# A change to a kernel

A Trainium2 kernel in raw Bass. Each change is traced through the code before it is run; then its result is given, and at the end why.

## The inputs

From the reference program:

~~~python
kernel_name = 'mk_xattn_ffn_d1_seqx_r8_06e3af'
~~~

The reference program's inputs, by name, type and shape:

~~~text
x: float32 [16, 64, 512]
ctx_4096: float32 [16, 64, 512]
L0_xattn_Wq: float32 [512, 512]
L0_xattn_bq: float32 [512]
L0_xattn_Wk: float32 [512, 512]
L0_xattn_bk: float32 [512]
L0_ffn_gate_w: float32 [16, 512]
L0_ffn_w_gate_up: float32 [16, 256, 512]
L0_ffn_w_down: float32 [16, 512, 128]
L0_ffn_shared_w_gate_up: float32 [1024, 512]
L0_ffn_shared_w_down: float32 [512, 512]
~~~

## The kernel

This version passes the check below. Parts that the changes do not touch are left out, as marked.

~~~python
from contextlib import ExitStack
import concourse.bass as bass
from concourse import mybir
F32 = mybir.dt.float32
F32R = mybir.dt.float32r
BF16 = mybir.dt.bfloat16
I32 = mybir.dt.int32
U32 = mybir.dt.uint32
ALU = mybir.AluOpType
ACT = mybir.ActivationFunctionType
AX = mybir.AxisListType
P = 128
def xattn_moe(nc, x, ctx_t, ctx_n, wq_t, wk_t, bq, bk, gate_t, moe_gu_t, moe_dn_t, sh_gu_t, sh_dn_t, out):
    _, NT, D = x.shape
    T = NT * P
    C = D // P
    SEQ = 64
    NE = gate_t.shape[2]
    TOPK = 2
    FE = moe_dn_t.shape[0]
    SC = sh_dn_t.shape[1]
    HALF = NT // 2
    HW = HALF * P
    NS = T * TOPK // P + NE - 1
    SCALE = float(D) ** -0.5
    EPS = 1e-5
    xn_dram = nc.dram_tensor("xn_dram", (T, D), F32, kind="Internal").ap()
    y_dram = nc.dram_tensor("y_dram", (NS * P, D), F32, kind="Internal").ap()
    with ExitStack() as ctx:
        def sb(name, shape, dt=F32):
            return ctx.enter_context(nc.sbuf_tensor(name, shape, dt))
        def sem(name):
            return ctx.enter_context(nc.semaphore(name))
        bank = [ctx.enter_context(nc.psum_tensor(f"bank{i}", [P, 512], F32)) for i in range(8)]
        KB = 1024
        base = (nc.sbuf_base + 63) // 64 * 64
        ctx.enter_context(nc.sbuf_tensor("fence", [P, (base - nc.sbuf_base + 192 * KB) // 4 + 8], F32))
        def at(name, kb, shape, dt=F32):
            return nc.alloc_sbuf_tensor_at(name, shape, dt, offset=base + int(kb * KB))
        GUW = C * 2 * FE
# ... lines 41 to 48 left out
        wq_raw = at("wq_raw", 72, [P, C, D])
        sh_raw = at("sh_raw", 64, [P, SC, 2, C, P])
        wkT = at("wkT", 96, [P, 2, C, D], F32R)
        ctx_raw = [at(f"ctx_raw{h}", 112 + 8 * h, [P, C, HW]) for h in range(2)]
        sh_gu = [at(f"sh_gu{i}", 96 + 16 * i, [P, SC, 2, C, P], F32R) for i in range(2)]
        lgT = at("lgT", 0, [NE, 2, HW])
        sh_dn = at("sh_dn", 128, [P, SC, D])
        sh_dn2 = [at("sh_dn_hi", 120, [P, SC, D], F32R), at("sh_dn_lo", 128, [P, SC, D], F32R)]
        xs = at("xs", 136, [P, NT, D])
        xn = at("xn", 152, [P, NT, D])
        xT = [at("xT0", 80, [P, 2, C, HW], F32R), at("xT1", 168, [P, 2, C, HW], F32R)]
        NG = 4
        grow = [at(f"grow{i}", 152 + 2 * i, [P, D]) for i in range(NG)]
        rowhot = [at(f"rowhot{n}", 152 + n / 4, [P, P], BF16) for n in range(NT * TOPK)]
        slothot = at("slothot", 156, [P, NT * TOPK, 2, 32], BF16)
        past = at("past", 158, [1, 32, NE])
        wsp = [at(f"wsp{i}", 96 + 8 * i, [P, 2, C, 2 * FE], F32R) for i in range(2)]
        gT = [at(f"gT{i}", 112 + 4 * i, [P, 2, C, P], F32R) for i in range(2)]
        sg = [at(f"sg{i}", 168 + i / 2, [P, FE]) for i in range(2)]
        hh = [at(f"hh{i}", 169 + i / 2, [P, FE]) for i in range(2)]
        hT = [at(f"hT{i}", 170 + i / 2, [P, P]) for i in range(2)]
        ys = [at(f"ys{i}", 172 + 2 * i, [P, D]) for i in range(2)]
        hsT = [at("hsT0", 184, [P, SC, HW]), at("hsT1", 160, [P, SC, HW])]
        hsT_lo = [at("hsT_lo0", 184, [P, SC, HW], F32R), at("hsT_lo1", 160, [P, SC, HW], F32R)]
        hsT_hi = [at(f"hsT_hi{t}", (176, 96)[t // HALF] + 2 * (t % HALF), [P, SC, P], F32R) for t in range(NT)]
        NB = 8
        gback = [at(f"gback{i}", (152, 104)[i // NG] + 2 * (i % NG), [P, D]) for i in range(NB)]
        gate = sb("gate", [P, C, NE])
        gate2 = [sb(f"gate2{i}", [P, C, NE], F32R) for i in range(2)]
        bqs = sb("bqs", [P, C])
        bks = sb("bks", [P, C])
        ident = sb("ident", [P, P])
        before = sb("before", [P, P], BF16)
        ones = sb("ones", [P, P], BF16)
        iota_f = sb("iota_f", [P, P])
        tile_no = sb("tile_no", [P, NT])
        tile_row = sb("tile_row", [P, 1])
# ... lines 86 to 92 left out
        E = [hsT[0][:, h, :].rearrange("p (t k) -> p t k", t=HALF) for h in range(2)]
        ET = hsT[0][:, 2, :].rearrange("p (t k) -> p t k", t=HALF)
# ... lines 95 to 97 left out
        silu_s = [sb(f"silu_s{i}", [P, HW]) for i in range(2)]
# ... lines 99 to 119 left out
        slot_i = sb("slot_i", [P, NT, TOPK], I32)
        slot_f = sb("slot_f", [P, NT, TOPK])
        inrow = sb("inrow", [P, NT, TOPK])
        last_e = sb("last_e", [1, NE])
        slot_e = sb("slot_e", [1, 32])
        slot_exp = sb("slot_exp", [1, 32], I32)
        src_tile = sb("src_tile", [P, 32])
        src_rows = sb("src_rows", [P, 32], U32)
        ld = {n: sem(f"ld_{n}") for n in (
            "small", "key0", "key1", "key2", "key3", "ctx1", "x0", "x1", "wq", "ctxN", "shgu", "shdn", "dn0", "dn1", "gu0", "gu1", "gu2", "gu3")}
        split_hi = {n: sem(f"hi_{n}") for n in ("wk", "ctx1", "wq", "shgu", "gate")}
        split_lo = {n: sem(f"lo_{n}") for n in ("wk", "ctx1", "wq", "shgu", "gate")}
        const_step = sem("const_step")
        const_ready = sem("const_ready")
        dve_step = sem("dve_step")
        zeroed = sem("zeroed")
        var_ready = sem("var_ready")
        rstd_ready = sem("rstd_ready")
        xn_ready = sem("xn_ready")
        xn_stored = sem("xn_stored")
        proj_done = sem("proj_done")
        proj_out = sem("proj_out")
        ring_done = sem("ring_done")
        ring_hi = sem("ring_hi")
        ring_out = sem("ring_out")
# ... lines 145 to 157 left out
        up_done = sem("up_done")
# ... lines 159 to 162 left out
        exp_table = sem("exp_table")
# ... lines 164 to 167 left out
        rows_ready = sem("rows_ready")
        gathered = [sem(f"gathered{i}") for i in range(NG)]
        turned = sem("turned")
        w_hi = sem("w_hi")
# ... lines 172 to 178 left out
        hT_out = sem("hT_out")
        y_done = sem("y_done")
        y_out = sem("y_out")
        y_stored = [sem(f"y_stored{i}") for i in range(2)]
        back = [sem(f"back{i}") for i in range(NB)]
        back_used = sem("back_used")
        dn_hi = sem("dn_hi")
        dn_lo = sem("dn_lo")
        hs_hi = sem("hs_hi")
        hs_lo = [sem(f"hs_lo{h}") for h in range(2)]
        stored = sem("stored")
        LOOP0 = 4
        LOOPN = (NS - 1 - LOOP0) // NG
        def slot_steps(eng, step):
            for s in range(LOOP0):
                step(s, s)
            with eng.Fori(0, LOOPN) as i:
                for u in range(NG):
                    step(NG * i + (LOOP0 + u), LOOP0 + u)
            for s in range(LOOP0 + NG * LOOPN, NS):
                step(s, s)
        def ge(eng, s, value):
            if not isinstance(value, int) or value > 0:
                eng.wait_ge(s, value)
        def expert_of(eng, s):
            src = slot_exp[0:1, s:s + 1] if isinstance(s, int) else slot_exp[0:1, bass.ds(s, 1)]
            return eng.value_load(src, min_val=0, max_val=NE - 1)
        def raw_gu(e, a):
            return moe_gu[:, bass.ds(e * GUW + a * 2 * FE, 4 * FE)].rearrange("p (c i) -> p c i", c=2)
        RING = [4, 5] * 6 + [4, 5, 0, 1] + [4, 5] * 2 + [4, 5, 6, 7] + [4, 5] * 4
        def ring_before(m):
            return max((k + 1 for k in range(m) if RING[k] == RING[m]), default=0)
        block = ctx.enter_context(nc.Block())
        @block.sync
        def _(sp):
            def load(name, dst, src):
                sp.dma_start(dst, src).then_inc(ld[name], 16)
            for c in range(C):
                load(f"key{c}", wk_raw[:, c], wk_t[:, c])
            load("x0", xs[:, 0:HALF, :], x[:, 0:HALF, :])
            load("small", bqs[:], bq)
            load("small", bks[:], bk)
            load("small", gate[:], gate_t)
            load("ctx1", ctx_raw[1][:], ctx_t[:, :, HW:T])
            load("wq", wq_raw[:], wq_t)
            load("x1", xs[:, HALF:NT, :], x[:, HALF:NT, :])
            load("ctxN", ctxN[:], ctx_n)
            load("shdn", sh_dn[:], sh_dn_t)
            sp.wait_ge(proj_done, 4)
            sp.wait_ge(split_lo["wk"], 1)
            sp.wait_ge(split_lo["wq"], 1)
            load("shgu", sh_raw[:], sh_gu_t)
            gu_flat = moe_gu_t.rearrange("p e c i -> p (e c i)")
            dn_flat = moe_dn_t.rearrange("p e d -> p (e d)")
            sp.wait_ge(proj_done, 16)
            load("gu3", moe_gu[:, 12288:16384], gu_flat[:, 12288:16384])
            sp.wait_ge(split_lo["shgu"], 2)
            load("dn0", moe_dn[:, 0:4096], dn_flat[:, 0:4096])
            sp.wait_ge(score_done, 2)
            load("gu1", moe_gu[:, 4096:8192], gu_flat[:, 4096:8192])
            load("gu2", moe_gu[:, 8192:12288], gu_flat[:, 8192:12288])
            for h in range(2):
                sp.wait_ge(xn_ready, NT + HALF * (h + 1))
                sp.dma_start(xn_dram[h * HW:(h + 1) * HW, :].rearrange("(t p) d -> p t d", p=P),
                             xn[:, h * HALF:(h + 1) * HALF, :]).then_inc(xn_stored, 16)
            def store(s, m):
                sp.wait_ge(y_out, s + 1)
                dst = y_dram[bass.ds(s * P, P), :] if not isinstance(s, int) else y_dram[s * P:(s + 1) * P, :]
                sp.dma_start(dst, ys[m % 2][:]).then_inc(y_stored[m % 2], 16)
            sp.wait_ge(logit_done, 2)
            load("gu0", moe_gu[:, 0:4096], gu_flat[:, 0:4096])
            sp.wait_ge(up_done, SC)
            load("dn1", moe_dn[:, 4096:8192], dn_flat[:, 4096:8192])
            slot_steps(sp, store)
            for t in range(NT):
                sp.wait_ge(back_used, TOPK * (t + 1))
                sp.dma_start(out[:, t, :], xs[:, t, :]).then_inc(stored, 16)
            sp.wait_ge(stored, 16 * NT)
        @block.gpsimd
        def _(pool):
            steps = [0]
            def then(ins):
                steps[0] += 1
                ins.then_inc(const_step, 1)
                pool.wait_ge(const_step, steps[0])
            nc.gpsimd.memset(neg_half[:], -0.5).then_inc(const_ready, 1)
            then(nc.gpsimd.memset(ident[:], 0.0))
# ... lines 266 to 270 left out
            def rsqrt(n):
                a = 2 * (n % HALF)
                b = a + 2
                pool.wait_ge(var_ready, n + 1)
                nc.gpsimd.tensor_tensor(out=rstd[:, a:b], in0=vareps[:, a:b], in1=neg_half[:, a:b],
                                        op=ALU.pow).then_inc(rstd_ready, 1)
            pool.wait_ge(const_ready, 3)
            def lo_of(name, n, lo, raw, hi):
                pool.wait_ge(split_hi[name], n)
                nc.gpsimd.tensor_tensor(out=lo, in0=raw, in1=hi.bitcast(F32), op=ALU.subtract).then_inc(split_lo[name], 1)
            rsqrt(0)
# ... lines 282 to 287 left out
            nc.gpsimd.affine_select(out=before[:], in_=before[:], compare_op=ALU.is_gt, fill=0.0, base=0,
                                    pattern=[[1, P]], channel_multiplier=-1).then_inc(const_ready, 1)
            nc.gpsimd.iota(iota_f[:], pattern=[[1, P]], base=0, channel_multiplier=0,
                           allow_small_or_imprecise_dtypes=True).then_inc(const_ready, 1)
            nc.gpsimd.iota(tile_no[:], pattern=[[1, NT]], base=0, channel_multiplier=0,
                           allow_small_or_imprecise_dtypes=True).then_inc(const_ready, 1)
            nc.gpsimd.iota(tile_row[:], pattern=[[0, 1]], base=0, channel_multiplier=1,
                           allow_small_or_imprecise_dtypes=True).then_inc(const_ready, 1)
            nc.gpsimd.iota(steps128[:], pattern=[[P, 8]], base=0, channel_multiplier=0,
                           allow_small_or_imprecise_dtypes=True).then_inc(const_ready, 1)
            then(nc.gpsimd.memset(lower_e[:], 1.0))
            nc.gpsimd.affine_select(out=lower_e[:], in_=lower_e[:], compare_op=ALU.is_gt, fill=0.0, base=0,
                                    pattern=[[1, NE], [-1, NE]], channel_multiplier=0).then_inc(const_ready, 1)
            for i in range(2):
                lo_of("shgu", i + 1, sh_gu[1][:, 2 * i:2 * i + 2], sh_raw[:, 2 * i:2 * i + 2], sh_gu[0][:, 2 * i:2 * i + 2])
            for n in range(HALF, 2 * HALF):
                rsqrt(n)
            pool.wait_ge(src_ready, 1)
            pool.wait_ge(xn_stored, 32)
            for s in range(NS):
                ge(pool, turned, s - NG + 1)
                nc.gpsimd.indirect_dma_start(
                    out=grow[s % NG][:], out_offset=None, in_=xn_dram,
                    in_offset=bass.IndirectOffsetOnAxis(ap=src_rows[:, s:s + 1], axis=0),
                ).then_inc(gathered[s % NG], 16)
                if NG <= s < NG + SC:
                    c = s - NG
                    pool.wait_ge(dn_hi, c + 1)
                    nc.gpsimd.tensor_tensor(out=sh_dn2[1][:, c], in0=sh_dn[:, c], in1=sh_dn2[0][:, c].bitcast(F32),
                                            op=ALU.subtract).then_inc(dn_lo, 1)
            for t in range(HALF):
                pool.wait_ge(hs_hi, t + 1)
                r = slice(t * P, (t + 1) * P)
                nc.gpsimd.tensor_tensor(out=hsT_lo[0][:, :, r], in0=hsT[0][:, :, r], in1=hsT_hi[t][:].bitcast(F32),
                                        op=ALU.subtract).then_inc(hs_lo[0], 1)
            pool.wait_ge(turned, NS)
            pool.wait_ge(y_stored[0], 16 * ((NS + 1) // 2))
            pool.wait_ge(y_stored[1], 16 * (NS // 2))
            pool.wait_ge(rows_ready, 1)
            for n in range(NT * TOPK):
                t, k = n // TOPK, n % TOPK
                ge(pool, back_used, n - NB + 1)
                nc.gpsimd.indirect_dma_start(
                    out=gback[n % NB][:], out_offset=None, in_=y_dram,
                    in_offset=bass.IndirectOffsetOnAxis(ap=rows_u[:, t, k:k + 1], axis=0),
                ).then_inc(back[n % NB], 16)
        @block.tensor
        def _(pe):
            def mm(o, w, m, start, stop):
                return nc.tensor.matmul(o, w, m, start=start, stop=stop)
            def mm3(o, w, m, start, stop):
                mm(o, w(0), m(0), start, False)
                mm(o, w(0), m(1), False, False)
                return mm(o, w(1), m(0), False, stop)
            def project_raw():
                for c in range(C):
                    pe.wait_ge(ld[f"key{c}"], 32)
                    for o in range(C):
                        last = mm(bank[o][:], wk_raw[:, c, o * P:(o + 1) * P], ctx_raw[0][:, c, :], c == 0, c == C - 1)
                        if c == C - 1:
                            last.then_inc(proj_done, 1)
            def project(n, w, mov, o):
                pe.wait_ge(proj_out, n - 3)
                for c in range(C):
                    last = mm3(bank[n % 4][:], lambda i: w[:, i, c, o * P:(o + 1) * P], lambda i: mov[:, i, c, :],
                               c == 0, c == C - 1)
                last.then_inc(proj_done, 1)
            def ring(m):
                ge(pe, ring_out, ring_before(m))
                return bank[RING[m]]
            def turn_xn(m, h, xn_before, js):
                for j in js:
                    t = h * HALF + j
                    pe.wait_ge(xn_ready, xn_before + t + 1)
                    b = ring(m + j)
                    for c in range(C):
                        last = nc.tensor.transpose(b[:, c * P:(c + 1) * P], xn[:, t, c * P:(c + 1) * P], ident[:])
                    last.then_inc(ring_done, 1)
            def scores(h, js):
                pe.wait_ge(proj_out, 12 + 4 * h)
                if h:
                    pe.wait_ge(shifted, 1)
                for j in js:
                    a = (h * HALF + j) * P
                    for c in range(C):
                        last = mm(bank[6][:, j * P:(j + 1) * P], qT[:, c, a:a + P], kT[:, c, a:a + P],
                                  c == 0, c == C - 1)
                if HALF - 1 in js:
                    last.then_inc(score_done, 1)
            def turn_exp(h):
                pe.wait_ge(exp_done, h + 1)
                if h:
                    pe.wait_ge(et_out, 1)
                for j in range(HALF):
                    last = nc.tensor.transpose(bank[7][:, j * P:(j + 1) * P], E[h][:, j, :], ident[:])
                last.then_inc(et_done, 1)
            def attend(m, h, js):
                pe.wait_ge(et_out, h + 1)
                pe.wait_ge(ld["ctxN"], 16)
                for j in js:
                    b = ring(m + j)
                    mm(b[:], ET[:, j, :], ctxN[:, h * HALF + j, :], True, True).then_inc(ring_done, 1)
            def shared(h, j, g):
                n = h * SC + j
                if n >= 2:
                    pe.wait_ge(pair_out, n - 1)
                for c in range(C):
                    last = mm3(bank[2 * (n % 2) + g][:], lambda i: sh_gu[i][:, j, g, c, :],
                               lambda i: xT[h][:, i, c, :], c == 0, c == C - 1)
                last.then_inc((gate_done, up_done)[g], 1)
            def logits(h):
                for c in range(C):
                    last = mm3(bank[7 - h][0:NE, :], lambda i: gate2[i][:, c, :], lambda i: xT[h][:, i, c, :],
                               c == 0, c == C - 1)
                last.then_inc(logitT_done, 1)
            def turn_logits(h):
                pe.wait_ge(logitT_out, h + 1)
                for j in range(HALF):
                    t = h * HALF + j
                    last = nc.tensor.transpose(bank[7][:, t * NE:(t + 1) * NE], lgT[:, h, j * P:(j + 1) * P],
                                               ident[0:NE, 0:NE])
                last.then_inc(logit_done, 1)
            def shared_down(t):
                if t < HALF:
                    pe.wait_ge(hs_lo[0], t + 1)
                else:
                    pe.wait_ge(hs_lo[1], t - HALF + 1)
                b = ring(24 + t)
                r = slice(t % HALF * P, (t % HALF + 1) * P)
                hs = (hsT_hi[t], hsT_lo[t // HALF][:, :, r])
                for c in range(SC):
                    last = mm3(b[:], lambda i: hs[i][:, c, :], lambda i: sh_dn2[i][:, c, :], c == 0, c == SC - 1)
                last.then_inc(ring_done, 1)
            project_raw()
            pe.wait_ge(const_ready, 2)
            turn_xn(0, 0, 0, (0, 1))
            pe.wait_ge(split_lo["wk"], 1)
            pe.wait_ge(split_lo["ctx1"], 1)
            project(4, wkT, ctx1T, 0)
            turn_xn(0, 0, 0, (2, 3))
            for o in range(1, C):
                project(4 + o, wkT, ctx1T, o)
            pe.wait_ge(split_lo["wq"], 1)
            pe.wait_ge(ring_out, 4)
            project(8, wqT, xT[0], 0)
# ... lines 433 to 461 left out
            turn_xn(20, 1, NT, range(HALF))
            shared(0, 2, 0)
            pe.wait_ge(ring_out, 24)
            logits(1)
            turn_logits(0)
            shared(0, 2, 1)
            turn_logits(1)
            shared(0, 3, 0)
            shared(0, 3, 1)
            shared(1, 0, 0)
            pe.wait_ge(picked_ready, 1)
            pe.wait_ge(const_ready, 9)
            W = NT * NE
            pk = picked[:].rearrange("p t e -> p (t e)")
            mm(bank[7][:, 0:W], before[:], pk, True, False)
            for d in range(1, NT):
                mm(bank[7][:, d * NE:W], ones[:], pk[:, 0:W - d * NE], False, d == NT - 1)
            for t in range(NT):
                last = mm(bank[6][:, 256:256 + NE], ones[:], picked[:, t, :], t == 0, t == NT - 1)
            last.then_inc(count_done, 1)
            shared(1, 0, 1)
            shared(1, 1, 0)
            shared(1, 1, 1)
            pe.wait_ge(slothot_ready, 2)
            for n in range(NT * TOPK):
                pe.wait_ge(rowhot_ready, n + 1)
                last = mm(bank[7][:, 256:320], rowhot[n][:], slothot[:, n].rearrange("p a s -> p (a s)"), n == 0,
                          n == NT * TOPK - 1)
            last.then_inc(map_done, 1)
            shared(1, 2, 0)
            shared(1, 2, 1)
            pe.wait_ge(exp_table, 1)
            for n in ("dn0", "dn1", "gu0", "gu1", "gu2", "gu3"):
                pe.wait_ge(ld[n], 16)
            def turn(s, m):
                g = m % NG
                pe.wait_ge(gathered[g], 16 * ((s - g) // NG + 1) if isinstance(s, int) else loop_turn(s, m))
                ge(pe, gT_out, s - 1)
                b = bank[4 + m % 2]
                for c in range(C):
                    last = nc.tensor.transpose(b[:, c * P:(c + 1) * P], grow[g][:, c * P:(c + 1) * P], ident[:])
                last.then_inc(turned, 1)
            def gate_up(s, m, chunks):
                if 0 in chunks:
                    pe.wait_ge(gT_out, s + 1)
                    ge(pe, h_ready, s - 1)
                pe.wait_ge(w_lo, 2 * s + (1 if 0 in chunks else 2))
                for c in chunks:
                    last = mm3(bank[m % 2][:, 0:2 * FE], lambda i: gT[m % 2][:, i, c, :],
                               lambda i: wsp[m % 2][:, i, c, :], c == 0, c == C - 1)
                if C - 1 in chunks:
                    last.then_inc(gu_done, 1)
            def turn_h(s, m):
                if isinstance(s, int) and s == 0:
                    pe.wait_ge(pair_out, 2 * SC)
                pe.wait_ge(h_ready, s + 1)
                ge(pe, hT_out, s - 1)
                nc.tensor.transpose(bank[2 + m % 2][:, 0:P], hh[m % 2][:], ident[:]).then_inc(h_turned, 1)
            def down(s, m, e):
                pe.wait_ge(hT_out, s + 1)
                ge(pe, y_out, s - 1)
                mm(bank[6 + m % 2][:], hT[m % 2][:], moe_dn[:, bass.ds(e * D, D)], True, True).then_inc(y_done, 1)
            counter = [None]
            def loop_turn(s, m):
                return 16 * counter[0] + 16 * (m // NG + 1)
            def step(s, m):
                more = not (isinstance(s, int) and s + 1 >= NS)
                if m:
                    e = expert_of(pe, s - 1)
                if more:
                    turn(s + 1, m + 1)
                gate_up(s, m, (0, 1))
                if m:
                    turn_h(s - 1, m - 1)
                gate_up(s, m, (2, 3))
                if m:
                    down(s - 1, m - 1, e)
            turn(0, 0)
            shared(1, 3, 0)
            shared(1, 3, 1)
            pe.wait_ge(pair_out, 2 * SC - 1)
            for s in range(LOOP0):
                step(s, s)
            with pe.Fori(0, LOOPN) as i:
                counter[0] = i
                for u in range(NG):
                    step(NG * i + (LOOP0 + u), LOOP0 + u)
            for s in range(LOOP0 + NG * LOOPN, NS):
                step(s, s)
            turn_h(NS - 1, NS - 1)
            down(NS - 1, NS - 1, expert_of(pe, NS - 1))
            pe.wait_ge(dn_lo, SC)
            for t in range(NT):
                shared_down(t)
        @block.scalar
        def _(act):
            for c in range(C):
                act.dma_start(ctx_raw[0][:, c], ctx_t[:, c, 0:HW]).then_inc(ld[f"key{c}"], 16)
            def proj_evac(n, dst, bias, h, o):
                if n == 0:
                    act.wait_ge(ld["small"], 48)
                act.wait_ge(proj_done, n + 1)
                nc.scalar.activation(dst[:, o, h * HW:(h + 1) * HW], bank[n % 4][:], ACT.Identity,
                                     bias=bias[:, o:o + 1]).then_inc(proj_out, 1)
            def hi_of(name, hi, raw):
                if name != "wk":
                    act.wait_ge(ld[name], 16)
                nc.scalar.copy(hi, raw).then_inc(split_hi[name], 1)
            def xT_hi(m, h, js):
                for j in js:
                    act.wait_ge(ring_done, m + j + 1)
                    nc.scalar.copy(xT[h][:, 0, :, j * P:(j + 1) * P],
                                   bank[RING[m + j]][:].rearrange("p (c t) -> p c t", c=C)).then_inc(ring_hi, 1)
            def softmax_exp(h):
                act.wait_ge(shifted, h + 1)
                for b in range(2):
                    r = slice(b * SEQ, (b + 1) * SEQ)
                    last = nc.scalar.activation(E[h][r, :, r], E[h][r, :, r], ACT.Exp, scale=SCALE)
                    if b == 0:
                        last.then_inc(exp_half, 1)
                last.then_inc(exp_done, 1)
            def et_evac(h):
                act.wait_ge(et_done, h + 1)
                if h:
                    act.wait_ge(ring_done, 12)
                nc.scalar.copy(ET, bank[7][:].rearrange("p (t k) -> p t k", t=HALF)).then_inc(et_out, 1)
            def pair_silu_step(n):
                act.wait_ge(gate_done, n + 1)
                if n >= 2:
                    act.wait_ge(pair_out, n - 1)
                nc.scalar.activation(silu_s[n % 2][:], bank[2 * (n % 2)][:], ACT.Silu).then_inc(pair_silu, 1)
            for c in range(C):
                act.wait_ge(ld[f"key{c}"], 32)
# ... lines 595 to 626 left out
            def logitT_evac(h):
                act.wait_ge(logitT_done, h + 1)
                if h == 0:
                    act.wait_ge(ring_done, 20)
                nc.scalar.copy(lgT[:, h, :], bank[7 - h][0:NE, :]).then_inc(logitT_out, 1)
            logitT_evac(0)
# ... lines 633 to 637 left out
            nc.scalar.activation(prob[:], prob[:], ACT.Exp).then_inc(rexp, 1)
            for n in range(3, 2 * SC - 1):
                pair_silu_step(n)
            act.wait_ge(exp_table, 1)
            for n in ("gu0", "gu1", "gu2", "gu3"):
                act.wait_ge(ld[n], 16)
            act.wait_ge(up_done, 2 * SC - 2)
            def weights_hi(s, m, e):
                ge(act, gu_done, s - 1)
                nc.scalar.copy(wsp[m % 2][:, 0], moe_gu[:, bass.ds(e * GUW, GUW)].rearrange("p (c i) -> p c i", c=C))\
                    .then_inc(w_hi, 1)
            def tokens_hi(s, m):
                act.wait_ge(turned, s + 1)
                ge(act, gu_done, s - 1)
                nc.scalar.copy(gT[m % 2][:, 0], bank[4 + m % 2][:].rearrange("p (c t) -> p c t", c=C))\
                    .then_inc(gT_hi, 1)
            counter = [None]
            def out_y(s, m):
                act.wait_ge(y_done, s + 1)
                if isinstance(s, int):
                    ge(act, y_stored[m % 2], 16 * (s // 2))
                else:
                    act.wait_ge(y_stored[m % 2], 32 * counter[0] + 16 * (m // 2))
                nc.scalar.copy(ys[m % 2][:], bank[6 + m % 2][:]).then_inc(y_out, 1)
            def down_hi(c):
                nc.scalar.copy(sh_dn2[0][:, c], sh_dn[:, c]).then_inc(dn_hi, 1)
            def inner_hi(t):
                r = slice(t % HALF * P, (t % HALF + 1) * P)
                nc.scalar.copy(hsT_hi[t][:], hsT[t // HALF][:, :, r]).then_inc(hs_hi, 1)
            def step(s, m):
                if m >= 2:
                    out_y(s - 2, m - 2)
                if not (isinstance(s, int) and s + 1 >= NS):
                    tokens_hi(s + 1, m + 1)
                if not (isinstance(s, int) and s + 2 >= NS):
                    e = expert_of(act, s + 2)
                act.wait_ge(gu_done, s + 1)
                ge(act, h_ready, s - 1)
                nc.scalar.activation(sg[m % 2][:], bank[m % 2][:, 0:FE], ACT.Silu).then_inc(silu_done, 1)
                if not (isinstance(s, int) and s + 2 >= NS):
                    weights_hi(s + 2, m + 2, e)
                if isinstance(s, int):
                    if s == 0:
                        act.wait_ge(ld["shdn"], 16)
                    if s < SC:
                        down_hi(s)
                    if s == NS - 2:
                        act.wait_ge(pair_out, 2 * SC)
                    if s >= NS - 2:
                        for t in range(2):
                            inner_hi(2 * (s - NS + 2) + t)
            weights_hi(0, 0, expert_of(act, 0))
            tokens_hi(0, 0)
            pair_silu_step(2 * SC - 1)
            act.wait_ge(up_done, 2 * SC)
            weights_hi(1, 1, expert_of(act, 1))
            for s in range(LOOP0):
                step(s, s)
            with act.Fori(0, LOOPN) as i:
                counter[0] = i
                for u in range(NG):
                    step(NG * i + (LOOP0 + u), LOOP0 + u)
            for s in range(LOOP0 + NG * LOOPN, NS):
                step(s, s)
            out_y(NS - 2, NS - 2)
            out_y(NS - 1, NS - 1)
            for t in range(HALF, NT):
                inner_hi(t)
        @block.vector
        def _(dve):
            steps = [0]
            def then(ins):
                steps[0] += 1
                ins.then_inc(dve_step, 1)
                dve.wait_ge(dve_step, steps[0])
            def bn(t):
                then(nc.vector.bn_stats(stats[:, t, :], xs[:, t, :]))
                then(nc.vector.bn_aggr(meanvar[:, t, :], stats[:, t, :]))
            def var(a, b):
                nc.vector.tensor_scalar(vareps[:, a:b], meanvar[:, a:b, 1], EPS, None, ALU.add).then_inc(var_ready, 1)
            def lo_of(name, lo, raw, hi):
                dve.wait_ge(split_hi[name], 1)
                nc.vector.tensor_tensor(lo, raw, hi.bitcast(F32), ALU.subtract).then_inc(split_lo[name], 1)
            def normalise(layer, h):
                for t in range(h * HALF, (h + 1) * HALF):
                    if t % 2 == 0:
                        dve.wait_ge(rstd_ready, layer * HALF + t // 2 + 1)
                    nc.vector.tensor_scalar(xn[:, t, :], xs[:, t, :], meanvar[:, t, 0:1], rstd[:, t:t + 1],
                                            ALU.subtract, ALU.mult).then_inc(xn_ready, 1)
            def xT_lo(m, h, js):
                for j in js:
                    dve.wait_ge(ring_hi, hi_count(m, j))
                    nc.vector.tensor_tensor(xT[h][:, 1, :, j * P:(j + 1) * P],
                                            bank[RING[m + j]][:].rearrange("p (c t) -> p c t", c=C),
                                            xT[h][:, 0, :, j * P:(j + 1) * P].bitcast(F32), ALU.subtract)\
                        .then_inc(ring_out, 1)
            def hi_count(m, j):
                return {0: 0, 4: 4, 12: 8, 20: 12}[m] + j + 1
# ... lines 736 to 749 left out
            def softmax_sum(h):
                dve.wait_ge(exp_done, h + 1)
                dve.wait_ge(exp_half, h + 1)
                a, b = h * HALF, (h + 1) * HALF
                then(nc.vector.tensor_reduce(ssum[:, a:b], E[h], AX.X, ALU.add))
                then(nc.vector.reciprocal(rsum[:, a:b], ssum[:, a:b]))
            def residual(m, h, js):
                for j in js:
                    t = h * HALF + j
                    dve.wait_ge(ring_done, m + j + 1)
                    nc.vector.scalar_tensor_tensor(out=xs[:, t, :], in0=bank[RING[m + j]][:],
                                                   scalar=rsum[:, t:t + 1], in1=xs[:, t, :],
                                                   op0=ALU.mult, op1=ALU.add).then_inc(ring_out, 1)
                for j in js:
                    dve.wait_ge(ring_out, m + j + 1)
                    bn(h * HALF + j)
                var(h * HALF + js[0], h * HALF + js[0] + 2)
            def pair_mul(n):
                dve.wait_ge(pair_silu, n + 1)
                dve.wait_ge(up_done, n + 1)
                nc.vector.tensor_tensor(hsT[n // SC][:, n % SC, :], bank[2 * (n % 2) + 1][:], silu_s[n % 2][:], ALU.mult)\
                    .then_inc(pair_out, 1)
            def add_shared(t):
                dve.wait_ge(ring_done, 24 + t + 1)
                nc.vector.tensor_tensor(xs[:, t, :], bank[RING[24 + t]][:], xs[:, t, :], ALU.add).then_inc(ring_out, 1)
            for h in range(2):
                dve.wait_ge(ld[f"x{h}"], 16)
                for t in range(h * HALF, (h + 1) * HALF):
                    bn(t)
                    if t % 2:
                        var(t - 1, t + 1)
                if h == 0:
                    lo_of("wk", wkT[:, 1], wk_raw[:], wkT[:, 0])
                    normalise(0, 0)
                    lo_of("ctx1", ctx1T[:, 1], ctx_raw[1][:], ctx1T[:, 0])
                    xT_lo(0, 0, range(HALF))
            normalise(0, 1)
            xT_lo(4, 1, range(HALF))
# ... lines 788 to 795 left out
            softmax_sum(1)
            pair_mul(0)
            residual(16, 1, (0, 1))
            residual(16, 1, (2, 3))
# ... lines 800 to 806 left out
            def over_e(ap):
                return ap.unsqueeze(2).to_broadcast([P, NT, NE])
# ... lines 809 to 820 left out
            for k in range(TOPK):
                then(nc.vector.tensor_tensor(pick[k][:], it, over_e(topf[:, :, k]), ALU.is_equal))
            nc.vector.tensor_tensor(picked[:], pick[0][:], pick[1][:], ALU.add).then_inc(picked_ready, 1)
            then(nc.vector.tensor_tensor(wsum[:], top[:, :, 0], top[:, :, 1], ALU.add))
            then(nc.vector.reciprocal(wrec[:], wsum[:]))
# ... lines 826 to 835 left out
            then(nc.vector.scalar_tensor_tensor(out=place[:], in0=first[:].unsqueeze(1).to_broadcast([P, NT, NE]),
                                                scalar=float(P),
                                                in1=bank[7][:, 0:NT * NE].rearrange("p (t e) -> p t e", t=NT),
                                                op0=ALU.mult, op1=ALU.add))
            for k in range(TOPK):
                then(nc.vector.tensor_tensor(placed[k][:], pick[k][:], place[:], ALU.mult))
            for k in range(TOPK):
                then(nc.vector.tensor_reduce(rows[:, :, k], placed[k][:], AX.X, ALU.add))
            then(nc.vector.tensor_copy(rows_i[:], rows[:]))
            nc.vector.tensor_copy(rows_u[:], rows[:]).then_inc(rows_ready, 1)
            then(nc.vector.tensor_scalar(slot_i[:], rows_i[:], 7, None, ALU.arith_shift_right))
            then(nc.vector.tensor_copy(slot_f[:], slot_i[:]))
            then(nc.vector.scalar_tensor_tensor(out=inrow[:], in0=slot_f[:], scalar=-float(P), in1=rows[:],
                                                op0=ALU.mult, op1=ALU.add))
            R = NT * TOPK
            sf = slot_f[:].rearrange("p t k -> p (t k)")
            ir = inrow[:].rearrange("p t k -> p (t k)")
            dve.wait_ge(xn_stored, 32)
            its = iota_f[:, 0:32].unsqueeze(1).to_broadcast([P, R, 32])
            sfs = sf.unsqueeze(2).to_broadcast([P, R, 32])
            then(nc.vector.tensor_tensor(slothot[:, :, 0, :], its, sfs, ALU.is_equal))
            nc.vector.tensor_tensor(slothot[:, :, 1, :].rearrange("p (t k) s -> p t k s", k=TOPK),
                                    slothot[:, :, 0, :].rearrange("p (t k) s -> p t k s", k=TOPK),
                                    tile_no[:].unsqueeze(2).unsqueeze(3).to_broadcast([P, NT, TOPK, 32]), ALU.mult)\
                .then_inc(slothot_ready, 1)
            dve.wait_ge(slothot_ready, 1)
            nc.vector.tensor_scalar(slothot[:, :, 0, :], slothot[:, :, 0, :], tile_row[:, 0:1], None, ALU.mult)\
                .then_inc(slothot_ready, 1)
            for n in range(R):
                nc.vector.tensor_scalar(rowhot[n][:], iota_f[:], ir[:, n:n + 1], None, ALU.is_equal)\
                    .then_inc(rowhot_ready, 1)
            pair_mul(4)
            then(nc.vector.tensor_tensor(last_e[:], first[0:1, :], ntile[0:1, :], ALU.add))
            then(nc.vector.tensor_tensor(past[:], last_e[:].unsqueeze(1).to_broadcast([1, 32, NE]),
                                         iota_f[0:1, 0:32].unsqueeze(2).to_broadcast([1, 32, NE]), ALU.is_le))
            then(nc.vector.tensor_reduce(slot_e[:], past[:], AX.X, ALU.add))
            nc.vector.tensor_scalar(slot_exp[:], slot_e[:], float(NE - 1), None, ALU.min).then_inc(exp_table, 1)
            dve.wait_ge(map_done, 1)
            then(nc.vector.tensor_copy(src_tile[:], bank[7][:, 288:320]))
            nc.vector.scalar_tensor_tensor(out=src_rows[:], in0=src_tile[:], scalar=float(P), in1=bank[7][:, 256:288],
                                           op0=ALU.mult, op1=ALU.add).then_inc(src_ready, 1)
            pair_mul(5)
            pair_mul(6)
            def out_h(s, m):
                dve.wait_ge(h_turned, s + 1)
                ge(dve, y_done, s - 1)
                nc.vector.tensor_copy(hT[m % 2][:], bank[2 + m % 2][:, 0:P]).then_inc(hT_out, 1)
            def mul_h(s, m):
                dve.wait_ge(silu_done, s + 1)
                ge(dve, h_turned, s - 1)
                nc.vector.tensor_tensor(hh[m % 2][:], bank[m % 2][:, FE:2 * FE], sg[m % 2][:], ALU.mult)\
                    .then_inc(h_ready, 1)
            def weights_lo(s, m, e, a):
                dve.wait_ge(w_hi, s + 1)
                nc.vector.tensor_tensor(wsp[m % 2][:, 1, a:a + 2, :], raw_gu(e, a),
                                        wsp[m % 2][:, 0, a:a + 2, :].bitcast(F32), ALU.subtract).then_inc(w_lo, 1)
            def tokens_lo(s, m):
                dve.wait_ge(gT_hi, s + 1)
                nc.vector.tensor_tensor(gT[m % 2][:, 1], bank[4 + m % 2][:].rearrange("p (c t) -> p c t", c=C),
                                        gT[m % 2][:, 0].bitcast(F32), ALU.subtract).then_inc(gT_out, 1)
            def step(s, m):
                more = not (isinstance(s, int) and s + 1 >= NS)
                if more:
                    e = expert_of(dve, s + 1)
                    weights_lo(s + 1, m + 1, e, 0)
                if m:
                    out_h(s - 1, m - 1)
                if more:
                    tokens_lo(s + 1, m + 1)
                mul_h(s, m)
                if more:
                    weights_lo(s + 1, m + 1, e, 2)
            dve.wait_ge(exp_table, 1)
            e = expert_of(dve, 0)
            weights_lo(0, 0, e, 0)
# ... lines 911 to 915 left out
            def combine(t):
                for k in range(TOPK):
                    n = t * TOPK + k
                    dve.wait_ge(back[n % NB], 16 * (n // NB + 1))
                    if k:
                        dve.wait_ge(back_used, n)
                    last = nc.vector.scalar_tensor_tensor(out=xs[:, t, :], in0=gback[n % NB][:],
                                                          scalar=wtop[:, t, k:k + 1], in1=xs[:, t, :],
                                                          op0=ALU.mult, op1=ALU.add)
                    last.then_inc(back_used, 1)
            def inner_lo(t):
                dve.wait_ge(hs_hi, t + 1)
                r = slice(t % HALF * P, (t % HALF + 1) * P)
                nc.vector.tensor_tensor(hsT_lo[1][:, :, r], hsT[1][:, :, r], hsT_hi[t][:].bitcast(F32), ALU.subtract)\
                    .then_inc(hs_lo[1], 1)
            inner_lo(4)
            add_shared(0)
# ... lines 933 to 943 left out
_OUT = ((16, 64, 512), 'float32')
def kernel(x, ctx_4096, L0_xattn_Wq, L0_xattn_bq, L0_xattn_Wk, L0_xattn_bk, L0_ffn_gate_w, L0_ffn_w_gate_up,
# ... lines 946 to 949 left out
    def feature_chunks(a):
        a = np.asarray(a)
        a = a.reshape(a.shape[:-1] + (a.shape[-1] // 128, 128))
        return np.ascontiguousarray(np.moveaxis(a, (-1, -2), (0, 1)))
    def token_tiles(a):
        a = np.asarray(a).reshape(8, 128, 512)
        return np.ascontiguousarray(a.transpose(1, 0, 2))
# ... lines 957 to 973 left out
    args = [nc.dram_tensor(n, a.shape, mybir.dt.from_np(a.dtype), kind="ExternalInput").ap()
            for n, a in arrays.items()]
    out = nc.dram_tensor("out", (128, 8, 512), F32, kind="ExternalOutput").ap()
# ... lines 977 to 981 left out
~~~

## The check

Each version is built for the chip and then run in the instruction-level simulator with its race detector on. The run must end, and the outputs must be finite and agree with the reference within bounds. A version can fail by a data race, a semaphore race, a deadlock, NaN or inf, wrong values, a read of memory that it has not written, or a refusal by the build. The simulator fills memory that was never written with NaN and refuses most reads of bytes that still belong to an earlier tile.

## Change 1, to the kernel above

~~~diff
--- before.py
+++ after.py
@@ -62,8 +62,8 @@
         rowhot = [at(f"rowhot{n}", 152 + n / 4, [P, P], BF16) for n in range(NT * TOPK)]
         slothot = at("slothot", 156, [P, NT * TOPK, 2, 32], BF16)
         past = at("past", 158, [1, 32, NE])
-        wsp = [at(f"wsp{i}", 96 + 8 * i, [P, 2, C, 2 * FE], F32R) for i in range(2)]
-        gT = [at(f"gT{i}", 112 + 4 * i, [P, 2, C, P], F32R) for i in range(2)]
+        wsp = [at(f"wsp{i}", 96 + 16 * i, [P, 2, C, 2 * FE], F32R) for i in range(2)]
+        gT = [at(f"gT{i}", 104 + 4 * i, [P, 2, C, P], F32R) for i in range(2)]
         sg = [at(f"sg{i}", 168 + i / 2, [P, FE]) for i in range(2)]
         hh = [at(f"hh{i}", 169 + i / 2, [P, FE]) for i in range(2)]
         hT = [at(f"hT{i}", 170 + i / 2, [P, P]) for i in range(2)]
@@ -129,6 +129,7 @@
             "small", "key0", "key1", "key2", "key3", "ctx1", "x0", "x1", "wq", "ctxN", "shgu", "shdn", "dn0", "dn1", "gu0", "gu1", "gu2", "gu3")}
         split_hi = {n: sem(f"hi_{n}") for n in ("wk", "ctx1", "wq", "shgu", "gate")}
         split_lo = {n: sem(f"lo_{n}") for n in ("wk", "ctx1", "wq", "shgu", "gate")}
+        warm_ready = sem("warm_ready")
         const_step = sem("const_step")
         const_ready = sem("const_ready")
         dve_step = sem("dve_step")
@@ -188,14 +189,15 @@
         hs_lo = [sem(f"hs_lo{h}") for h in range(2)]
         stored = sem("stored")
         LOOP0 = 4
-        LOOPN = (NS - 1 - LOOP0) // NG
+        UNROLL = 2 * NG
+        LOOPN = (NS - 1 - LOOP0) // UNROLL
         def slot_steps(eng, step):
             for s in range(LOOP0):
                 step(s, s)
             with eng.Fori(0, LOOPN) as i:
-                for u in range(NG):
-                    step(NG * i + (LOOP0 + u), LOOP0 + u)
-            for s in range(LOOP0 + NG * LOOPN, NS):
+                for u in range(UNROLL):
+                    step(UNROLL * i + (LOOP0 + u), LOOP0 + u)
+            for s in range(LOOP0 + UNROLL * LOOPN, NS):
                 step(s, s)
         def ge(eng, s, value):
             if not isinstance(value, int) or value > 0:
@@ -306,6 +308,8 @@
             pool.wait_ge(xn_stored, 32)
             for s in range(NS):
                 ge(pool, turned, s - NG + 1)
+                if s == NG - 1:
+                    pool.wait_ge(exp_table, 1)
                 nc.gpsimd.indirect_dma_start(
                     out=grow[s % NG][:], out_offset=None, in_=xn_dram,
                     in_offset=bass.IndirectOffsetOnAxis(ap=src_rows[:, s:s + 1], axis=0),
@@ -407,17 +411,18 @@
                     last = nc.tensor.transpose(bank[7][:, t * NE:(t + 1) * NE], lgT[:, h, j * P:(j + 1) * P],
                                                ident[0:NE, 0:NE])
                 last.then_inc(logit_done, 1)
-            def shared_down(t):
-                if t < HALF:
-                    pe.wait_ge(hs_lo[0], t + 1)
-                else:
-                    pe.wait_ge(hs_lo[1], t - HALF + 1)
+            def shared_down(t, chunks=range(SC)):
+                pe.wait_ge(hs_lo[t // HALF], t % HALF + 1)
                 b = ring(24 + t)
                 r = slice(t % HALF * P, (t % HALF + 1) * P)
                 hs = (hsT_hi[t], hsT_lo[t // HALF][:, :, r])
-                for c in range(SC):
+                for c in chunks:
                     last = mm3(b[:], lambda i: hs[i][:, c, :], lambda i: sh_dn2[i][:, c, :], c == 0, c == SC - 1)
-                last.then_inc(ring_done, 1)
+                if SC - 1 in chunks:
+                    last.then_inc(ring_done, 1)
+            pe.wait_ge(warm_ready, 1)
+            for _ in range(4):
+                mm(bank[7][:, 0:256], silu_s[0][:, 0:P], silu_s[0][:, 0:256], True, True)
             project_raw()
             pe.wait_ge(const_ready, 2)
             turn_xn(0, 0, 0, (0, 1))
@@ -482,13 +487,13 @@
             shared(1, 0, 1)
             shared(1, 1, 0)
             shared(1, 1, 1)
+            shared(1, 2, 0)
             pe.wait_ge(slothot_ready, 2)
             for n in range(NT * TOPK):
                 pe.wait_ge(rowhot_ready, n + 1)
                 last = mm(bank[7][:, 256:320], rowhot[n][:], slothot[:, n].rearrange("p a s -> p (a s)"), n == 0,
                           n == NT * TOPK - 1)
             last.then_inc(map_done, 1)
-            shared(1, 2, 0)
             shared(1, 2, 1)
             pe.wait_ge(exp_table, 1)
             for n in ("dn0", "dn1", "gu0", "gu1", "gu2", "gu3"):
@@ -523,7 +528,7 @@
                 mm(bank[6 + m % 2][:], hT[m % 2][:], moe_dn[:, bass.ds(e * D, D)], True, True).then_inc(y_done, 1)
             counter = [None]
             def loop_turn(s, m):
-                return 16 * counter[0] + 16 * (m // NG + 1)
+                return 16 * (UNROLL // NG) * counter[0] + 16 * (m // NG + 1)
             def step(s, m):
                 more = not (isinstance(s, int) and s + 1 >= NS)
                 if m:
@@ -536,22 +541,24 @@
                 gate_up(s, m, (2, 3))
                 if m:
                     down(s - 1, m - 1, e)
+            shared(1, 3, 0)
             turn(0, 0)
-            shared(1, 3, 0)
             shared(1, 3, 1)
             pe.wait_ge(pair_out, 2 * SC - 1)
             for s in range(LOOP0):
                 step(s, s)
             with pe.Fori(0, LOOPN) as i:
                 counter[0] = i
-                for u in range(NG):
-                    step(NG * i + (LOOP0 + u), LOOP0 + u)
-            for s in range(LOOP0 + NG * LOOPN, NS):
+                for u in range(UNROLL):
+                    step(UNROLL * i + (LOOP0 + u), LOOP0 + u)
+            for s in range(LOOP0 + UNROLL * LOOPN, NS):
                 step(s, s)
+            pe.wait_ge(dn_lo, SC)
+            shared_down(0, (0, 1))
             turn_h(NS - 1, NS - 1)
+            shared_down(0, (2, 3))
             down(NS - 1, NS - 1, expert_of(pe, NS - 1))
-            pe.wait_ge(dn_lo, SC)
-            for t in range(NT):
+            for t in range(1, NT):
                 shared_down(t)
         @block.scalar
         def _(act):
@@ -657,7 +664,7 @@
                 if isinstance(s, int):
                     ge(act, y_stored[m % 2], 16 * (s // 2))
                 else:
-                    act.wait_ge(y_stored[m % 2], 32 * counter[0] + 16 * (m // 2))
+                    act.wait_ge(y_stored[m % 2], 16 * (UNROLL // 2) * counter[0] + 16 * (m // 2))
                 nc.scalar.copy(ys[m % 2][:], bank[6 + m % 2][:]).then_inc(y_out, 1)
             def down_hi(c):
                 nc.scalar.copy(sh_dn2[0][:, c], sh_dn[:, c]).then_inc(dn_hi, 1)
@@ -687,17 +694,18 @@
                         for t in range(2):
                             inner_hi(2 * (s - NS + 2) + t)
             weights_hi(0, 0, expert_of(act, 0))
+            weights_hi(1, 1, expert_of(act, 1))
+            act.wait_ge(up_done, 2 * SC - 1)
             tokens_hi(0, 0)
             pair_silu_step(2 * SC - 1)
             act.wait_ge(up_done, 2 * SC)
-            weights_hi(1, 1, expert_of(act, 1))
             for s in range(LOOP0):
                 step(s, s)
             with act.Fori(0, LOOPN) as i:
                 counter[0] = i
-                for u in range(NG):
-                    step(NG * i + (LOOP0 + u), LOOP0 + u)
-            for s in range(LOOP0 + NG * LOOPN, NS):
+                for u in range(UNROLL):
+                    step(UNROLL * i + (LOOP0 + u), LOOP0 + u)
+            for s in range(LOOP0 + UNROLL * LOOPN, NS):
                 step(s, s)
             out_y(NS - 2, NS - 2)
             out_y(NS - 1, NS - 1)
@@ -772,6 +780,7 @@
             def add_shared(t):
                 dve.wait_ge(ring_done, 24 + t + 1)
                 nc.vector.tensor_tensor(xs[:, t, :], bank[RING[24 + t]][:], xs[:, t, :], ALU.add).then_inc(ring_out, 1)
+            nc.vector.memset(silu_s[0][:, 0:256], 1.0).then_inc(warm_ready, 1)
             for h in range(2):
                 dve.wait_ge(ld[f"x{h}"], 16)
                 for t in range(h * HALF, (h + 1) * HALF):
@@ -861,19 +870,21 @@
             dve.wait_ge(slothot_ready, 1)
             nc.vector.tensor_scalar(slothot[:, :, 0, :], slothot[:, :, 0, :], tile_row[:, 0:1], None, ALU.mult)\
                 .then_inc(slothot_ready, 1)
+            pair_mul(4)
             for n in range(R):
                 nc.vector.tensor_scalar(rowhot[n][:], iota_f[:], ir[:, n:n + 1], None, ALU.is_equal)\
                     .then_inc(rowhot_ready, 1)
-            pair_mul(4)
             then(nc.vector.tensor_tensor(last_e[:], first[0:1, :], ntile[0:1, :], ALU.add))
-            then(nc.vector.tensor_tensor(past[:], last_e[:].unsqueeze(1).to_broadcast([1, 32, NE]),
-                                         iota_f[0:1, 0:32].unsqueeze(2).to_broadcast([1, 32, NE]), ALU.is_le))
-            then(nc.vector.tensor_reduce(slot_e[:], past[:], AX.X, ALU.add))
-            nc.vector.tensor_scalar(slot_exp[:], slot_e[:], float(NE - 1), None, ALU.min).then_inc(exp_table, 1)
+            nc.vector.tensor_tensor(past[:], last_e[:].unsqueeze(1).to_broadcast([1, 32, NE]),
+                                    iota_f[0:1, 0:32].unsqueeze(2).to_broadcast([1, 32, NE]), ALU.is_le)\
+                .then_inc(dve_step, 1)
+            steps[0] += 1
             dve.wait_ge(map_done, 1)
             then(nc.vector.tensor_copy(src_tile[:], bank[7][:, 288:320]))
             nc.vector.scalar_tensor_tensor(out=src_rows[:], in0=src_tile[:], scalar=float(P), in1=bank[7][:, 256:288],
                                            op0=ALU.mult, op1=ALU.add).then_inc(src_ready, 1)
+            then(nc.vector.tensor_reduce(slot_e[:], past[:], AX.X, ALU.add))
+            nc.vector.tensor_scalar(slot_exp[:], slot_e[:], float(NE - 1), None, ALU.min).then_inc(exp_table, 1)
             pair_mul(5)
             pair_mul(6)
             def out_h(s, m):
~~~

### Trace

1. The hunks in diff order:
   - `wsp[1]` moves from 104 to 112 KB, and `gT` from 112/116 to 104/108 KB.
   - New semaphore `warm_ready`.
   - `UNROLL = 2 * NG` changes the loop in `slot_steps`, PE and ACT.
   - Pool waits on `exp_table` before gather s=3.
   - `shared_down` takes `chunks`.
   - Four warm-up matmuls go to `bank[7]` from `silu_s[0]`.
   - `shared(1, 2, 0)` moves before the map matmuls.
   - `loop_turn` scales by `UNROLL // NG`.
   - `shared(1, 3, 0)` goes before `turn(0, 0)`; the first `shared_down` is split around `turn_h(NS - 1)`.
   - `out_y` gets a new multiplier.
   - ACT issues `weights_hi(1)` earlier, with a wait `up_done >= 2 * SC - 1`.
   - DVE memsets `silu_s[0]`; `pair_mul(4)` moves before `rowhot`; the reduce of `past` and `slot_exp` move after `src_ready`.

2. Sizes. D=512, C=4, SC=4, NT=8. The loads of 16384 and 8192 words give NE=16 and FE=128, so NS = 16+15 = 31. A `wsp` buffer is 2·4·256·4 = 8 KB and a `gT` buffer 4 KB. The new map is wsp0 96–104, gT0 104–108, gT1 108–112, wsp1 112–120. No overlap among them, and `sh_dn_hi` still begins at 120.

3. Do the new places hit live `sh_gu`? Each j takes 2·4·128·4 = 4 KB. `sh_gu[0]` j0..j3 lie at 96, 100, 104, 108; `sh_gu[1]` at 112, 116, 120, 124. So wsp0 and wsp1 cover j0 and j1 of the two parts, gT0 covers j2 and gT1 j3 of part 0. ACT's `act.wait_ge(up_done, 2 * SC - 2)` is 6, the increment of `shared(1,1,1)` (n=5), so j0 and j1 are finished before both `weights_hi` calls. The Trainium skill's tensor engine page says matmuls complete in program order, so the sixth increment covers all earlier ones. `tokens_hi(0)` follows `up_done >= 7`, meaning j2 is finished; `tokens_hi(1)` runs in step 0, after `up_done >= 8`. DVE's low halves follow `w_hi` and `gT_hi`. All four buffers are covered.

4. Later tenants: `gback[4..7]` at 104–112 now overlays gT instead of wsp1. Pool waits for `y_stored` 16·16 and 16·15, so all 31 slots are stored and every `gate_up` is over. `hsT_hi[4..7]` at 96–104 is written after `out_y(NS - 1)`, when wsp0 is dead. `sh_dn2[0]` is written after `up_done` 8.

5. Loop counts. LOOPN = 26//8 = 3, steps 4..27, tail 28..30. In the loop s = 8i+m. The turn of slot s needs 16·(s//4+1) = 32i + 16·(m//4+1), and `loop_turn` gives 16·2·i plus the same. First trip, turn of slot 5: g=1, 32; middle, i=1, m=12, slot 20: g=0, 32+64 = 96 = 16·6; last, i=2, m=12, slot 28: 64+64 = 128 = 16·8. For `out_y`, 16·(s//2) = 64i+16·(m//2), and the multiplier 16·4 is 64. Both parities agree because 8 is even. DVE's loop call falls in unprinted lines; its step uses only s and m%2.

6. `past` at 158–160 shares bytes with `grow[3]` (158–160). The reduce now comes after `src_ready`, so could gather 3 overwrite it? Pool waits `exp_table` at s=3, and that increment comes after the reduce completes under `then`. Gathers 0..2 touch 152–158, namely `rowhot` and `slothot`, released through `map_done` and `src_ready`.

7. `dve_step`: `past` increments without a wait while `steps[0]` rises to k+1; the copy of `src_tile` raises it to k+2 and waits for k+2. That value needs both increments, so `past` is complete before the reduce. No wait sits at k+1. `slot_e` also uses `then` before `slot_exp`.

8. Does the later `exp_table` make a cycle? It needs `map_done`. PE reaches the map after `shared(1,2,0)` (n=6), which waits `pair_out >= 5`, i.e. `pair_mul(4)`. With `pair_mul(4)` behind the rowhots or before them DVE needs `up_done` 5 (`shared(1,0,1)`, earlier on PE) and `pair_silu` 5. ACT does `pair_silu_step(4)` before its own `exp_table` wait, needing `gate_done` 5 and `pair_out` 3. The rowhots need nothing later from PE. ACT's `pair_silu_step(6)` needs `gate_done` 7, now before the map, and `pair_out` 5. The chain ends.
   `pair_mul(4)` writes `hsT[1]` at 160–168 where `xn` lay; DVE's `xn_stored` wait of 32 still precedes it.

9. Start of the slots: PE does `shared(1,3,0)`, needing `pair_out` 6 from `pair_mul(5)`, whose `up_done` 6 and silu are ready. Then `turn(0,0)` needs gather 0, not gated by `exp_table`. ACT's `tokens_hi(0)` needs `turned` 1 and then `pair_silu_step(7)` needs `gate_done` 8, already issued. `up_done` 7 comes from `shared(1,2,1)`, before both. Banks: n=7 uses 2 and 3, the turn bank 4, and `gate_up(0)` bank 0 after `pair_out` 7. The chain runs forward.

10. Warm-up. DVE memsets 256 fp32 columns of `silu_s[0]`, first on its queue, and PE waits `warm_ready` 1, so the reads see initialised bytes under the same name. 256 fp32 columns fit a bank. The next writer is `pair_silu_step(0)`, which waits `gate_done` 1, after the warm-ups on in-order PE. `bank[7]` has no open group then and its next use is also PE's; readers wait on later PE increments. The bits these matmuls set are cleared by later starting matmuls; transposes overwrite by their flags.

11. The split `shared_down(0)`: RING[24] is 4, and ring_before(24)=21. The last turn, slot 30, also used bank 4; `gate_up(30)` waited `gT_out >= 31`, after both its readers. `turn_h(30)` in the open group's middle writes bank 2, another zero region. The second part starts with c=2, start false, and increments `ring_done` once. `down(30)` writes bank 6.
   Can it hang? `hs_lo[0] >= 1` needs `inner_hi(0)`, in ACT step 29, needing `gu_done` 30 and `pair_out` 8; ACT there does not need h of slot 30. Pool reaches the subtraction after gather 30, which needs `turned` 28. `dn_lo` 4 comes from Pool's s=4..7, fed by ACT steps 0..3. All these precede PE's wait, so it is met.

12. Weighing. The riskiest new access is `tokens_hi(0)` into the bytes of `sh_gu[0]` j2, closed by `act.wait_ge(up_done, 2 * SC - 1)`; next is `grow[3]` over `past`, closed by Pool's `exp_table` wait. Both counts match. What remains open is the register use of the longer loop bodies, for which no printed line shows a limit. A pass is forecast.

Verdict before the run: it passes the check (chance of passing: 88 in 100).

### Result

The version passed the check.

## Why change 1 passed

A near version failed with a data race:

~~~text
RaceCondition: Single-core race (core 0)
WRITE(grow3_75) without proper synchronization with prior op READ(past_93) which is DVE instruction #166, but this WRITE is only synchronized with DVE instructions through #165. The current op is SDMA packets on SWDGE queue 0 (qPoolDynamic) engines 0,1,2,3,4,5,6,7,8,9,10,11,12,13,14,15 (#3 on engine 0).
Prior Instruction I-2973 : DVE TensorReduce out=[dt.float32@slot_e_set:[[32, 1], [1, 32]]] in=[dt.float32@past_93_set:[[512, 1], [16, 32], [1, 16]]] op=AluOpType.add axis=AxisListType.X  update:S[dve_step]++1
[cut]
~~~

From that version to this one:

~~~diff
--- before.py
+++ after.py
@@ -309,4 +309,6 @@
             for s in range(NS):
                 ge(pool, turned, s - NG + 1)
+                if s == NG - 1:
+                    pool.wait_ge(exp_table, 1)
                 nc.gpsimd.indirect_dma_start(
                     out=grow[s % NG][:], out_offset=None, in_=xn_dram,
~~~

The riskiest spot is `grow[3]` over `past`. `past` sits at 158 KB, 32·16·4 = 2048 bytes on partition 0; `grow[3]` starts at 152 + 6 = 158 KB and takes 2048 bytes. Change 1 moves the `tensor_reduce` that reads `past` behind the increment of `src_ready`, while Pool starts its gathers after `pool.wait_ge(src_ready, 1)`. For s = 3, `ge(pool, turned, s - NG + 1)` is a wait for 0 and is dropped, so only `pool.wait_ge(exp_table, 1)` holds that gather. `exp_table` rises at `slot_exp`, after `then(...)` has waited for the reduce.

The near version lacks just these two lines. Its message names WRITE(grow3_75) against READ(past_93), DVE instruction #166, the TensorReduce, with synchronization only through #165, likely the `src_rows` instruction that raises `src_ready`. In the kernel before the change, the reduce preceded `src_ready` on DVE, and `then` waited for it, so the same overlap was safe.

The rule, from the message and the code: a gather may overwrite bytes that another engine reads only after a wait on an increment raised after their last read. What the unguarded gather would leave in `slot_exp` on a chip is not run.

The trace in hindsight. Step 6 decided it: it found the shared 158–160 KB and the `exp_table` wait that the near version's race shows to be needed. Step 11 is false at "gather 30, which needs `turned` 28": `ge(pool, turned, s - NG + 1)` gives 30 − 4 + 1 = 27; the conclusion stands. Step 5 is false at "its step uses only s and m%2": the DVE step also tests `if m:`, which is true for every loop trip (m = 4 to 11). Step 5 also rested on the left-out DVE loop call; the pass settles that, and step 12's doubt about registers in longer loop bodies, for the simulator.

To carry over. When a change moves a read of a buffer past the increment that releases a DMA, check which other buffers share its bytes, and that the first DMA into them waits on an increment raised after that read.
